# A change to a kernel

A Trainium2 kernel in raw Bass. Each change is traced through the code before it is run; then its result is given, and at the end why.

## The inputs

The reference program's inputs, by name, type and shape:

~~~text
x: float32 [16, 224, 512]
ctx_1024: float32 [16, 750, 512]
ctxb_2048x32: float32 [16, 750, 32]
g_xattn: float32 [1]
g_ffn: float32 [1]
L0_xattn_Wq: float32 [512, 512]
L0_xattn_bq: float32 [512]
L0_xattn_Wk: float32 [512, 512]
L0_xattn_bk: float32 [512]
L0_xattn_Wv: float32 [512, 512]
L0_xattn_bv: float32 [512]
L0_xattn_Wo: float32 [512, 512]
L0_xattn_bo: float32 [512]
L0_ffn_router_w: float32 [512, 16]
L0_ffn_wg_r: float32 [16, 512, 128]
L0_ffn_wu_r: float32 [16, 512, 128]
L0_ffn_wd_r: float32 [16, 128, 512]
L0_ffn_wg_s: float32 [2, 512, 256]
L0_ffn_wu_s: float32 [2, 512, 256]
L0_ffn_wd_s: float32 [2, 256, 512]
~~~

## The kernel

This version passes the check below. Parts that the changes do not touch are left out, as marked.

~~~python
from contextlib import ExitStack
import concourse.bass as bass
from concourse import mybir
F32 = mybir.dt.float32
F32R = mybir.dt.float32r
BF16 = mybir.dt.bfloat16
I32 = mybir.dt.int32
U32 = mybir.dt.uint32
ACT = mybir.ActivationFunctionType
ALU = mybir.AluOpType
AX = mybir.AxisListType
P = 128
B, L, D = 16, 224, 512
S, NF = 750, 32
H, DH = 16, 32
DC = D // P
HC = H // DC
QT, QW = 2, L // 2
KT, KW = 6, S // 6
# ... lines 20 to 24 left out
HALF_N = (512, S - 512)
HALF_K = (376, S - 376)
E_R = 16
TICKS = KT // 2 * HC
PHASES = KT // 2
PIECES = QT * H
ROWS = 3 * DH
SHIFTED = ROWS + 2
LOWEST = -3.4028234e38
# ... lines 34 to 40 stand in the diff
BANKS = 3
ITEMS = len(BODY)
BEFORE = len(SETUP) + len(FIRST) - ITEMS
def place(b, name):
    if not isinstance(b, int):
        return BEFORE + BODY.index(name)
    if b < 0:
        return SETUP.index(name)
    if b == 0:
        return len(SETUP) + FIRST.index(name)
# ... lines 51 to 60 left out
def key_half(name):
    half = "ab".index(name[2])
    return KEYS.index(name), int(name[1]), half * HALF_K[0], HALF_K[half]
def attention_phase(nc, x, ctx_t, ctxb, g_xattn, wq, bq, wk, bk, wv, bv, wo, bo, router_w,
                    x1, xn_rows, xn_cols, logits, ws_gu, ws_d, weights, parts, shared):
    q_dram = nc.dram_tensor("q_parts", (B, DC, HC, 2, DH, L), F32, kind="Internal").ap()
    k_dram = nc.dram_tensor("k_parts", (B, DC, 2, HC, DH, S), F32, kind="Internal").ap()
    energy_dram = nc.dram_tensor("energy", (B, S), F32, kind="Internal").ap()
    gate_dram = nc.dram_tensor("gate", (B, S), F32, kind="Internal").ap()
    es = ExitStack()
    with es:
        def sb(name, shape, dt=F32):
            return es.enter_context(nc.sbuf_tensor(name, shape, dt))
        def ps(name, shape):
            return es.enter_context(nc.psum_tensor(name, shape, F32))
        def sem(name):
            return es.enter_context(nc.semaphore(name))
        wk_hi, wk_lo, wv_hi, wv_lo = (weights[:, i, :].rearrange("p (c n) -> p c n", c=DC) for i in range(4))
        wq_sb = sb("wq_sb", [P, DC, D])
        wo_sb = sb("wo_sb", [P, DC, D])
        with ExitStack() as last_use:
            raw = last_use.enter_context(nc.sbuf_tensor("shared_raw", [P, DC * (2 * MID_S + D)], F32))
        gu_raw = raw[:, 0:DC * 2 * MID_S].rearrange("p (c n) -> p c n", c=DC)
        d_raw = raw[:, DC * 2 * MID_S:].rearrange("p (c n) -> p c n", c=DC)
        ctx_raw = sb("ctx_raw", [P, DC, S])
        ctx_hi = sb("ctx_hi", [P, DC, S], F32R)
        sb("raw_end", [P, DC * (2 * MID_S + D - 2 * S)])
        ctx_lo = parts[:, 0:DC * S].rearrange("p (c s) -> p c s", c=DC)
# ... lines 89 to 94 stand in the diff
        q_stack = sb("q_stack", [P, H, L], F32R)
        v_sb = sb("v_sb", [P, KT, D])
        probs_t = sb("probs_t", [P, 2, HC, 2 * L])
        acc = sb("acc", [P, HC, L])
        x_in = sb("x_in", [QW, QT, D])
        x_res = sb("x_res", [QW, QT, D])
# ... lines 101 to 104 left out
        gate_b = sb("gate_b", [P, S])
        bo_t = sb("bo_t", [P, D])
        ident = sb("ident", [P, P])
        ones_col = sb("ones_col", [P, DH])
        neg_max = sb("neg_max", [QW, 2, HC, QT])
        shift_rows = sb("shift_rows", [HC * QT, 2, QW], F32R)
# ... lines 111 to 129 left out
        pv = ps("pv", [P, 512])
        wk_in = sem("wk_in")
        wv_in = sem("wv_in")
        wq_in = sem("wq_in")
# ... lines 134 to 143 stand in the diff
        gate_ready = sem("gate_ready")
        tanh_ready = sem("tanh_ready")
        bvwo_done = sem("bvwo_done")
        bo_ready = sem("bo_ready")
# ... lines 148 to 165 left out
        ctx_lo_done = [sem(f"ctx_lo_done{r}") for r in range(2)]
        var_ready = sem("var_ready")
        pool_chain = sem("pool_chain")
# ... lines 169 to 194 left out
        KEY_N = len(KEYS)
        NORM_STEPS = 7
        PAIRS = HC // 2
        def stored_before(n, c):
            return n * (DC // 2) + c // 2
        def ticks(b, c, u):
            return b * DC * TICKS + c * TICKS + u
        def phases(b, c, p):
# ... lines 203 to 215 stand in the diff
            def in_register(value):
                return value if isinstance(value, int) else sp.snap(sp.to_reg(value))
            def wait_both(first, first_count, second, second_count):
                first_count, second_count = in_register(first_count), in_register(second_count)
# ... lines 220 to 227 left out
            def reload_raw(n, d):
                sp.wait_ge(ctx_lo_done[d % 2], (n - 1) * 2 + d // 2 + 1)
                load_raw(n, d)
            def load_gate(n):
                sp.dma_start(gate_b[:, :], gate_dram[bass.ds(n, 1), :].broadcast_to([P, S])).then_inc(gate_loaded, 16)
            def store_q(n, i, b):
                sp.wait_ge(proj_read[bank_of(b, f"Q{i}")], turn_of(b, f"Q{i}") + 1)
                for k in range(2):
                    for part, q_sb in enumerate((q_hi, q_lo)):
                        sp.dma_start(q_dram[bass.ds(n, 1), 2 * i + k, :, part, :, :].rearrange("a j p q -> (a j) p q"),
                                     q_sb[:, k, :].bitcast(F32)).then_inc(q_stored, 16)
            def store_k(n, c):
                sp.wait_ge(lo_done, n * KEY_N + KEYS.index(f"K{c}b") + 1)
                for part, k_sb in enumerate((k_hi, k_lo)):
                    sp.dma_start(k_dram[bass.ds(n, 1), c, part, :, :, :].rearrange("a j p s -> (a j p) s"),
                                 k_sb[:, c % 2, :].bitcast(F32)).then_inc(k_stored[c % 2], 16)
            def load_stack(n, c, tiles_done=None):
                tiles_done = None if tiles_done is None else in_register(tiles_done)
                q_landed = in_register(Q_SET * (n * 2 + c // 2 + 1))
                k_landed = in_register(K_SET * (stored_before(n, c) + 1))
                if tiles_done is not None:
                    sp.wait_ge(st_done, tiles_done)
                sp.wait_ge(q_stored, q_landed)
                for rows, w in (((0, 2 * DH), (0, 2)), ((2 * DH, ROWS), (0, 1))):
                    sp.dma_start(q_stack[rows[0]:rows[1], c * HC:(c + 1) * HC, :].bitcast(F32),
                                 q_dram[bass.ds(n, 1), c, :, w[0]:w[1], :, :].rearrange("a j w p q -> (a w p) j q"))\
                        .then_inc(stacked[c], 16)
                sp.wait_ge(k_stored[c % 2], k_landed)
                for row, part in enumerate((0, 0, 1)):
                    sp.dma_start(k_stack[row * DH:(row + 1) * DH, c * HC:(c + 1) * HC, :].bitcast(F32),
                                 k_dram[bass.ds(n, 1), c, part, :, :, :].rearrange("a j p s -> (a p) j s"))\
                        .then_inc(stacked[c], 16)
# ... lines 260 to 271 left out
                sp.dma_start(xn_cols[bass.ds(m, 1), :, :, :].rearrange("a p c q -> p (a c) q"), xn_t[:, :, :])\
                    .then_inc(cols_stored, 16)
            def store_logits(m, b):
# ... lines 275 to 291 stand in the diff
            sp.dma_start(bo_t[:, :], bo.rearrange("(a n) -> a n", a=1).broadcast_to([P, D])).then_inc(tabs_in, 16)
# ... lines 293 to 302 stand in the diff
            def batch(b, first, last):
                n = b + 1
                if not last:
                    if first:
                        sp.wait_ge(proj_done[bank_of(-1, "XT1")], turn_of(-1, "XT1") + 1)
# ... lines 308 to 313 left out
                load_stack(b, 3, None if first else ticks(b, 0, 0))
# ... lines 315 to 320 left out
                if not last:
                    store_q(n, 0, b)
                    store_k(n, 0)
                    load_stack(n, 0, ticks(b, 1, 0))
                if not first:
                    store_rows(b - 1)
                if not last:
                    store_q(n, 1, b)
                    store_k(n, 1)
                    load_stack(n, 1, ticks(b, 2, 0))
                    store_k(n, 2)
                    load_stack(n, 2, ticks(b, 3, 0))
# ... lines 333 to 337 left out
                if not last:
                    store_k(n, 3)
# ... lines 340 to 354 left out
        def _(pool):
            pool.memset(ident[:, :], 0.0).then_inc(consts, 1)
            pool.memset(minus_half[:, :], -0.5).then_inc(consts, 1)
            pool.memset(three_halves[:, :], 1.5).then_inc(consts, 1)
            pool.memset(zeros[:, :], 0.0).then_inc(consts, 1)
            pool.memset(ones_col[:, :], 1.0).then_inc(consts, 1)
            pool.wait_ge(consts, 5)
# ... lines 362 to 368 stand in the diff
            def norm_factor(p, normalized=None):
                def link(ins, n):
                    ins.then_inc(pool_chain, 1)
                    pool.wait_ge(pool_chain, p * NORM_STEPS + n)
# ... lines 373 to 377 left out
                link(nc.gpsimd.tensor_tensor(newton[:, :], newton[:, :], three_halves[0:QW, :], ALU.add), 5)
# ... lines 379 to 382 left out
                nc.gpsimd.tensor_tensor(neg_mean[:, :], zeros[0:QW, :], neg_mean[:, :], ALU.subtract)\
                    .then_inc(factor_ready, 1)
            def ctx_remainder(n, d):
                pool.wait_ge(ctx_hi_done, n * DC + d + 1)
                remainder(ctx_lo[:, d, :], ctx_raw[:, d, :], ctx_hi[:, d, :]).then_inc(ctx_lo_done[d % 2], 1)
            def key_low(n, name):
                s, c, at, w = key_half(name)
                pool.wait_ge(hi_done, n * KEY_N + s + 1)
                remainder(k_lo[:, c % 2, at:at + w], fresh[:, s % 2, 0:w], k_hi[:, c % 2, at:at + w]).then_inc(lo_done, 1)
            def tiles(c, p, pair, k):
                return probs_t[0:KW, (c * PHASES + p) % 2, 2 * pair:2 * pair + 2, k * L:(k + 1) * L]
            def add_first(b, c, pair):
# ... lines 395 to 397 left out
                nc.gpsimd.tensor_tensor(acc[0:KW, 2 * pair:2 * pair + 2, :], tiles(c, 0, pair, 0), tiles(c, 0, pair, 1),
                                        ALU.add).then_inc(added, 1)
            def add_pair(b, c, p, pair):
                both = acc[0:KW, 2 * pair:2 * pair + 2, :]
                pool.wait_ge(exped, ticks(b, c, p * HC + 2 * pair + 2))
                pool.wait_ge(added, phases(b, c, p - 1) * PAIRS + pair + 1)
                nc.gpsimd.tensor_tensor(both, both, tiles(c, p, pair, 0), ALU.add).then_inc(half_added, 1)
# ... lines 405 to 423 stand in the diff
                    add_pair(b - 1, 3, 2, 1)
                add_first(b, 0, 0)
                if not last:
# ... lines 427 to 442 left out
                if not last:
                    key_low(n, "K0a")
                add_pair(b, 1, 2, 0)
                if not last:
                    key_low(n, "K0b")
                add_pair(b, 1, 2, 1)
                add_first(b, 2, 0)
                if not last:
                    key_low(n, "K1a")
                add_first(b, 2, 1)
                if not last:
                    key_low(n, "K1b")
                add_pair(b, 2, 1, 0)
                if not last:
                    key_low(n, "K2a")
                add_pair(b, 2, 1, 1)
                if not last:
                    key_low(n, "K2b")
                add_pair(b, 2, 2, 0)
                if not last:
                    key_low(n, "K3a")
                add_pair(b, 2, 2, 1)
                add_first(b, 3, 0)
                if not last:
                    key_low(n, "K3b")
# ... lines 468 to 471 left out
                nc.gpsimd.tensor_tensor(x_res[:, :, :], x_res[:, :, :],
                                        bo_t[0:QW, :].unsqueeze(1).broadcast_to([QW, QT, D]), ALU.add).then_inc(res_ready, 1)
# ... lines 474 to 477 left out
                batch(b, False, False)
            batch(B - 1, False, True)
            add_pair(B - 1, 3, 2, 1)
# ... lines 481 to 488 stand in the diff
                    act.wait_ge(ctx_used, b * (DC - 1) + d + 1)
                elif b is not None:
                    act.wait_ge(proj_done[bank_of(b, "V5")], turn_of(b, "V5") + 1)
                act.activation(ctx_hi[:, d, :], ctx_raw[:, d, :], ACT.Copy).then_inc(ctx_hi_done, 1)
            def query_high(n, i, b):
                bank = bank_of(b, f"Q{i}")
                act.wait_ge(proj_done[bank], turn_of(b, f"Q{i}") + 1)
                if not (isinstance(n, int) and n == 0 and i == 0):
                    act.wait_ge(q_stored, Q_SET * (n * 2 + i))
                for k in range(2):
                    c = 2 * i + k
                    ins = act.activation(q_hi[:, k, :], proj[bank][:, k * L:(k + 1) * L], ACT.Identity, bias=bq_col[:, c:c + 1])
                ins.then_inc(q_hi_done, 1)
            def key_high(n, name, b):
                s, c, at, w = key_half(name)
                act.wait_ge(proj_read[bank_of(b, name)], turn_of(b, name) + 1)
                if not (isinstance(n, int) and n == 0 and c < 2):
                    act.wait_ge(k_stored[c % 2], K_SET * stored_before(n, c))
                act.activation(k_hi[:, c % 2, at:at + w], fresh[:, s % 2, 0:w], ACT.Copy).then_inc(hi_done, 1)
            def copy_values(n, kt, b):
                bank = bank_of(b, f"V{kt}")
                act.wait_ge(proj_done[bank], turn_of(b, f"V{kt}") + 1)
                if not (isinstance(n, int) and n == 0):
                    act.wait_ge(pv_done, phases(n - 1, DC - 1, kt // 2) + 1)
                act.activation(v_sb[0:KW, kt, :], proj[bank][0:KW, :], ACT.Copy).then_inc(proj_read[bank], 1)
# ... lines 514 to 524 left out
            def exponential(b, c, u):
                act.wait_ge(st_done, ticks(b, c, u) + 1)
                p = u // HC
                if not (isinstance(b, int) and ticks(b, c, u) < 2 * HC):
                    if u % HC == 0:
                        act.wait_ge(pv_done, phases(b, c, p) - 1)
                    if u % 2 == 0:
                        act.wait_ge(added, (phases(b, c, p) - 2) * PAIRS + u % HC // 2 + 1)
                act.activation(probs_t[0:KW, (c * PHASES + p) % 2, u % HC, :], st[u % 2][0:KW, 0:2 * L], ACT.Exp)\
                    .then_inc(exped, 1)
            def shift_high(b, c, body):
# ... lines 536 to 539 left out
                act.activation(shift_rows[:, 0, :], proj[bank][0:HC * QT, 0:QW], ACT.Copy).then_inc(shift_hi_done, 1)
# ... lines 541 to 548 left out
            def place_shift(b, c, body):
                act.wait_ge(proj_read[bank_of(body, f"SH{c}")], turn_of(body, f"SH{c}") + 1)
                if not (isinstance(b, int) and b == 0):
                    act.wait_ge(st_done, ticks(b - 1, c, TICKS))
                for part in range(2):
                    act.dma_start(q_stack[ROWS + part:ROWS + part + 1, c * HC:(c + 1) * HC, :].bitcast(F32)
# ... lines 555 to 584 stand in the diff
                    exponential(b, 0, u)
                    if u == 3:
                        copy_values(b, 4, b)
                    if u == 5:
                        copy_values(b, 5, b)
                    if u == 8:
                        place_shift(b, 1, b)
                    if not last and u in (4, 6, 7, 8):
                        ctx_high(n, (4, 6, 7, 8).index(u), b)
# ... lines 594 to 597 left out
                for u in range(TICKS):
# ... lines 599 to 605 left out
                    if not last and u == 6:
                        query_high(n, 0, b)
                    if u == 7:
                        shift_high(b, 2, b)
                    if not last and u == 7:
                        key_high(n, "K0a", b)
# ... lines 612 to 617 left out
                    if not last and u == 10:
                        key_high(n, "K0b", b)
                for u in range(TICKS):
# ... lines 621 to 623 left out
                    if not last and u == 0:
                        query_high(n, 1, b)
                    if not last and u == 2:
                        key_high(n, "K1a", b)
                    if not last and u == 4:
                        key_high(n, "K1b", b)
                    if not last and u == 6:
                        key_high(n, "K2a", b)
# ... lines 632 to 635 left out
                    if not last and u == 9:
                        key_high(n, "K2b", b)
                    if not last and u == 10:
                        key_high(n, "K3a", b)
                for u in range(TICKS):
# ... lines 641 to 643 left out
                    if not last and u == 1:
                        key_high(n, "K3b", b)
                    if not last and u == 6:
                        copy_values(n, 0, b)
# ... lines 648 to 651 left out
                    if not last and u == 9:
                        copy_values(n, 1, b)
# ... lines 654 to 667 left out
        def _(dve):
            links = [0]
            def link(ins, base=0):
                links[0] += 1
                ins.then_inc(dve_chain, 1)
                dve.wait_ge(dve_chain, base + links[0])
            nc.vector.memset(token[:, 0:1], 0.0).then_inc(cols_stored, PRE["cols_stored"])
            nc.vector.memset(token[:, 1:2], 0.0).then_inc(logits_stored, PRE["logits_stored"])
            def norm_statistics(rows, p, base):
# ... lines 677 to 683 left out
                nc.vector.tensor_scalar(var_eps[:, :], moments[:, :, 1], EPS, None, ALU.add).then_inc(var_ready, 1)
# ... lines 685 to 697 left out
            def add_result(b, t, m):
# ... lines 699 to 702 left out
                nc.vector.scalar_tensor_tensor(x_res[:, t, :], proj[bank][0:QW, :], tanh_g[0:QW, :], x_res[:, t, :],
                                               ALU.mult, ALU.add).then_inc(proj_read[bank], 1)
            def ctx_remainder(n, d):
                dve.wait_ge(ctx_hi_done, n * DC + d + 1)
                nc.vector.tensor_tensor(ctx_lo[:, d, :], ctx_raw[:, d, :], ctx_hi[:, d, :].bitcast(F32), ALU.subtract)\
                    .then_inc(ctx_lo_done[d % 2], 1)
            def shared_low(i):
# ... lines 710 to 712 left out
                nc.vector.tensor_tensor(lo[:, c, :], raw[:, c, :], hi[:, c, :].bitcast(F32), ALU.subtract)\
                    .then_inc(shared_lo, 1)
            def query_low(n, i, b):
                bank = bank_of(b, f"Q{i}")
                dve.wait_ge(q_hi_done, n * 2 + i + 1)
                for k in range(2):
                    c = 2 * i + k
                    ins = nc.vector.scalar_tensor_tensor(q_lo[:, k, :], proj[bank][:, k * L:(k + 1) * L], bq_col[:, c:c + 1],
                                                         q_hi[:, k, :].bitcast(F32), ALU.add, ALU.subtract)
                ins.then_inc(proj_read[bank], 1)
            def gate_keys(n, name, b):
                s, c, at, w = key_half(name)
                bank = bank_of(b, name)
                dve.wait_ge(proj_done[bank], turn_of(b, name) + 1)
                if not (isinstance(n, int) and n == 0 and s < 2):
                    dve.wait_ge(lo_done, n * KEY_N + s - 1)
                if s == 0:
                    dve.wait_ge(gate_loaded, n * 16 + 16)
                nc.vector.scalar_tensor_tensor(fresh[:, s % 2, 0:w], proj[bank][:, 0:w], bk_col[:, c:c + 1],
                                               gate_b[:, at:at + w], ALU.add, ALU.mult).then_inc(proj_read[bank], 1)
            def maximum(b, h, t):
                dve.wait_ge(scored, pieces(b, h, t) + 1)
                nc.vector.tensor_reduce(neg_max[:, h // HC % 2, h % HC, t:t + 1], score[0:QW, 0:S], axis=AX.X, op=ALU.max,
                                        negate=True).then_inc(maxed, 1)
            def next_maximum(b, h, t):
                if h < H:
                    maximum(b, h, t)
                elif not (isinstance(b, int) and b == B - 1):
                    maximum(b + 1, h - H, t)
            def shift_low(b, c, body):
                bank = bank_of(body, f"SH{c}")
                dve.wait_ge(shift_hi_done, b * DC + c + 1)
                nc.vector.tensor_tensor(shift_rows[:, 1, :], proj[bank][0:HC * QT, 0:QW], shift_rows[:, 0, :].bitcast(F32),
                                        ALU.subtract).then_inc(proj_read[bank], 1)
            def normalize_output(b, c, base, body=None):
                dve.wait_ge(summed, b * DC + c + 1)
                if body is not None:
                    dve.wait_ge(proj_done[bank_of(body, "O1")], turn_of(body, "O1") + 1)
                links[0] += 1
                nc.vector.tensor_scalar(pv[:, 0:L], pv[:, 0:L], LOWEST, None, ALU.max).then_inc(dve_chain, 1)
                link(nc.vector.reciprocal(out_t[:, c, :], pv[:, L:2 * L]), base)
# ... lines 754 to 764 stand in the diff
            link(nc.vector.tensor_scalar(e_max[0:B, :], e_max[0:B, :], 1.0 / NF, 1e-8, ALU.mult, ALU.add))
            link(nc.vector.reciprocal(e_rec[0:B, :], e_max[0:B, :]))
            link(nc.vector.tensor_scalar(gate_b[0:B, :], gate_b[0:B, :], 1.0 / NF, e_rec[0:B, :], ALU.mult, ALU.mult))
            link(nc.vector.tensor_scalar(gate_b[0:B, :], gate_b[0:B, :], THRESHOLD, 1.0 - GATE_LOW, ALU.is_gt, ALU.mult))
# ... lines 769 to 791 stand in the diff
            for h in (HC, HC + 1):
                for t in range(QT):
                    maximum(0, h, t)
            setup_links = links[0]
            first_links = [0]
            def batch(b, first, last):
# ... lines 798 to 829 left out
                if not last:
                    gate_keys(n, "K0a", b)
                next_maximum(b, 12, 1)
                shift_low(b, 2, b)
                if not last:
                    query_low(n, 0, b)
                next_maximum(b, 13, 0)
                if not last:
                    gate_keys(n, "K0b", b)
# ... lines 839 to 843 left out
                if not last:
                    query_low(n, 1, b)
                next_maximum(b, 14, 1)
                if not last:
                    gate_keys(n, "K1a", b)
                next_maximum(b, 15, 0)
                if not last:
                    gate_keys(n, "K1b", b)
# ... lines 852 to 857 left out
                if not last:
                    gate_keys(n, "K2a", b)
# ... lines 860 to 900 left out
        def _(pe):
            pe.wait_ge(consts, 6)
# ... lines 903 to 928 left out
            def project_q(i, b, steps):
                name = f"Q{i}"
                bank = take_proj(b, name) if steps[0] == 0 else proj[bank_of(b, name)]
                if steps[0] == 0 and i == 0:
                    for t in range(QT):
                        pe.wait_ge(proj_read[bank_of(b, f"XT{t}")], turn_of(b, f"XT{t}") + 1)
                for step in range(*steps):
                    k, d = divmod(step, DC)
                    c = 2 * i + k
                    ins = nc.tensor.matmul(bank[:, k * L:(k + 1) * L], wq_sb[:, d, c * P:(c + 1) * P], xn_t[:, d, :],
                                           start=(d == 0), stop=(d == DC - 1))
                if steps[1] == 2 * DC:
                    ins.then_inc(proj_done[bank_of(b, name)], 1)
            def project_k(n, name, b, chunks):
                _, c, at, w = key_half(name)
                bank = take_proj(b, name) if chunks[0] == 0 else proj[bank_of(b, name)]
                for d in range(*chunks):
                    if name == "K0a":
                        pe.wait_ge(ctx_lo_done[d % 2], n * 2 + d // 2 + 1)
                    for k, (wp, xp) in enumerate(((wk_hi, ctx_hi), (wk_hi, ctx_lo), (wk_lo, ctx_hi))):
                        ins = nc.tensor.matmul(bank[:, 0:w], wp[:, d, c * P:(c + 1) * P], xp[:, d, at:at + w],
                                               start=(d == 0 and k == 0), stop=(d == DC - 1 and k == 2))
                if chunks[1] == DC:
                    ins.then_inc(proj_done[bank_of(b, name)], 1)
            def project_v(kt, b, chunks):
                name = f"V{kt}"
                bank = take_proj(b, name) if chunks[0] == 0 else proj[bank_of(b, name)]
                for d in range(*chunks):
                    for k, (xp, wp) in enumerate(((ctx_hi, wv_hi), (ctx_hi, wv_lo), (ctx_lo, wv_hi))):
                        ins = nc.tensor.matmul(bank[0:KW, :], xp[:, d, kt * KW:(kt + 1) * KW], wp[:, d, :],
                                               start=(d == 0 and k == 0), stop=(d == DC - 1 and k == 2))
                    if kt == KT - 1 and d < DC - 1:
# ... lines 961 to 973 left out
            def score_rows(b, h, t):
                if h % HC == 0 and t == 0:
                    pe.wait_ge(stacked[h // HC], STACK_SET * (b + 1))
                if not (isinstance(b, int) and pieces(b, h, t) == 0):
                    pe.wait_ge(maxed, pieces(b, h, t))
                at = 0
                for w in HALF_N:
                    ins = nc.tensor.matmul(score[0:QW, at:at + w], q_stack[0:ROWS, h, t * QW:(t + 1) * QW],
                                           k_stack[0:ROWS, h, at:at + w], start=True, stop=True)
                    at += w
                ins.then_inc(scored, 1)
            def next_scores(b, h, t):
                if h < H:
                    score_rows(b, h, t)
                elif not (isinstance(b, int) and b == B - 1):
                    score_rows(b + 1, h - H, t)
            def turn_shift(b, c, body):
                bank = take_proj(body, f"SH{c}")
                pe.wait_ge(maxed, pieces(b, c * HC + HC, 0))
                nc.tensor.transpose(bank[0:HC * QT, 0:QW], neg_max[:, c % 2, :, :].rearrange("q j t -> q (j t)"),
                                    ident[0:QW, 0:QW]).then_inc(proj_done[bank_of(body, f"SH{c}")], 1)
            def score_columns(b, c, u):
# ... lines 996 to 999 left out
                h = c * HC + u % HC
                for k in range(2):
                    kt = u // HC * 2 + k
                    ins = nc.tensor.matmul(st[u % 2][0:KW, k * L:(k + 1) * L], k_stack[0:SHIFTED, h, kt * KW:(kt + 1) * KW],
                                           q_stack[0:SHIFTED, h, :], start=True, stop=True)
                ins.then_inc(st_done, 1)
            def attend(b, c, p):
# ... lines 1007 to 1009 left out
                if c == 0:
                    body = b if p == 2 else -1 if fixed and b == 0 else b - 1
                    for kt in (2 * p, 2 * p + 1):
                        pe.wait_ge(proj_read[bank_of(body, f"V{kt}")], turn_of(body, f"V{kt}") + 1)
                pe.wait_ge(exped, ticks(b, c, p * HC + HC))
                for k in range(2):
                    kt = 2 * p + k
                    for j in range(HC):
                        at = (c * HC + j) * DH
                        ins = nc.tensor.matmul(pv[j * DH:(j + 1) * DH, 0:L], v_sb[0:KW, kt, at:at + DH],
                                               probs_t[0:KW, (c * PHASES + p) % 2, j, k * L:(k + 1) * L],
                                               start=(kt == 0), stop=(kt == KT - 1))
                ins.then_inc(pv_done, 1)
            def sum_up(b, c):
                pe.wait_ge(added, phases(b, c, PHASES) * PAIRS)
                for j in range(HC):
                    ins = nc.tensor.matmul(pv[j * DH:(j + 1) * DH, L:2 * L], ones_col[0:KW, :], acc[0:KW, j, :],
                                           start=True, stop=True)
# ... lines 1028 to 1068 stand in the diff
                score_columns(b, 0, 0)
                next_scores(b, 6, 0)
                project_v(4, b, (0, 2))
# ... lines 1072 to 1097 left out
                turn_shift(b, 1, b)
# ... lines 1099 to 1116 left out
                if not last:
                    turn_x(n, 1, b)
                    project_k(n, "K0a", b, (0, 1))
                score_columns(b, 1, 1)
                if not last:
                    project_k(n, "K0a", b, (1, 2))
                next_scores(b, 10, 1)
                if not last:
                    project_k(n, "K0a", b, (2, 3))
                score_columns(b, 1, 2)
                if not last:
                    project_k(n, "K0a", b, (3, 4))
# ... lines 1129 to 1132 left out
                if not last:
                    project_q(0, b, (0, 3))
                score_columns(b, 1, 4)
                if not last:
                    project_q(0, b, (3, 4))
# ... lines 1138 to 1309 left out
def experts_phase(nc, x1, xn_rows, xn_cols, logits, g_ffn, w_gu, w_d, shared, out):
    y_slots = nc.dram_tensor("y_slots", (SLOT_TILES * P, D), F32, kind="Internal").ap()
    outer = ExitStack()
    with outer:
        def sb(name, shape, dt=F32):
            return outer.enter_context(nc.sbuf_tensor(name, shape, dt))
# ... lines 1316 to 1318 left out
        xc_in = outer.enter_context(nc.semaphore("xc_in"))
        xc_ready = outer.enter_context(nc.semaphore("xc_ready"))
# ... lines 1321 to 1324 left out
        with inner:
            def sbi(name, shape, dt=F32):
                return inner.enter_context(nc.sbuf_tensor(name, shape, dt))
# ... lines 1328 to 1332 left out
            routed_in = inner.enter_context(nc.semaphore("routed_in"))
# ... lines 1334 to 1343 left out
def slot_work(nc):
    with ExitStack() as es:
        def sb(name, shape, dt=F32):
            return es.enter_context(nc.sbuf_tensor(name, shape, dt))
        return {
            "logit": sb("logit", [QW, NTK, E_R]),
            "before": sb("before", [QW, P]),
# ... lines 1351 to 1363 left out
def head_and_slots(nc, x1, xn_cols, logits, g_ffn, w_gu, w_d, shared, gu_sb, d_sb, ident2, routed_in,
                   tanh_g2, weight, slot_i, slot_token, tile_expert, prev_expert, xc, xc_parts, work):
    es = ExitStack()
    with es:
        def sb(name, shape, dt=F32):
            return es.enter_context(nc.sbuf_tensor(name, shape, dt))
        def ps(name):
            return es.enter_context(nc.psum_tensor(name, [P, 512], F32))
        def sem(name):
            return es.enter_context(nc.semaphore(name))
        SC = MID_S // P
        LOADS = 4
        logit, before, ones, slot_iota, slot_iota_h, probs2, picked, any_pick, slot_e, key, run_t, row_hot, in_tile, full = (
            work[name] for name in ("logit", "before", "ones", "slot_iota", "slot_iota_h", "probs2", "picked", "any_pick",
                                    "slot_e", "key", "run_t", "row_hot", "in_tile", "full"))
# ... lines 1379 to 1407 left out
        earlier = ps("earlier")
# ... lines 1409 to 1571 left out
        def _(dve):
            links = [0]
            def link(ins):
                links[0] += 1
                ins.then_inc(chain3, 1)
                dve.wait_ge(chain3, links[0])
# ... lines 1578 to 1590 left out
            def finish(g):
                dve.wait_ge(total_in, 16 * (g + 1))
                for t in range(GT):
                    dve.wait_ge(down_done, GT * g + t + 1)
                    nc.vector.scalar_tensor_tensor(total[:, t, :], down_bank[t][0:QW, :], tanh_g2[0:QW, :], total[:, t, :],
                                                   ALU.mult, ALU.add).then_inc(total_ready, 1)
# ... lines 1597 to 1618 left out
            nc.vector.tensor_tensor(probs2[:, :, :], logit[:, :, :], by_expert(top[:, :]), ALU.subtract).then_inc(shifted, 1)
# ... lines 1620 to 1716 left out
            nc.vector.scalar_tensor_tensor(slot_token[:, :], table[:, 0:SLOT_TILES], float(QW), table_low[:, :],
                                           ALU.mult, ALU.add).then_inc(slots_done, 1)
# ... lines 1719 to 1787 left out
def split_columns(nc, dve, xc, xc_parts, chain, at, xc_ready, chunks=range(DC)):
    high, low = xc_parts[:, 0, :, :], xc_parts[:, 1, :, :]
    ahead = 0
    for n, d in enumerate(chunks):
# ... lines 1792 to 1795 left out
        nc.vector.tensor_tensor(low[:, d, :], xc[:, d, :], high[:, d, :].bitcast(F32), ALU.subtract).then_inc(xc_ready, 1)
def routed_experts(nc, xn_rows, xn_cols, y_slots, gu_sb, d_sb, ident2, slot_token, tile_expert, prev_expert,
                   routed_in, xc, xc_parts, xc_in, xc_ready):
    es = ExitStack()
    with es:
        def sb(name, shape, dt=F32):
            return es.enter_context(nc.sbuf_tensor(name, shape, dt))
        def ps(name):
            return es.enter_context(nc.psum_tensor(name, [P, 512], F32))
        def sem(name):
            return es.enter_context(nc.semaphore(name))
# ... lines 1807 to 1840 left out
        def _(pool):
            pool.memset(spare[:, :], 0.0).then_inc(spare_set, 1)
            pool.wait_ge(spare_set, 1)
            def take_waits(n):
                nc.gpsimd.tensor_tensor(spare[:, n:n + 1], spare[:, 7:8], spare[:, 7:8], ALU.add).then_inc(spare_set, 1)
# ... lines 1846 to 1991 left out
def shared_and_combine(nc, x1, xn_cols, y_slots, shared, tanh_g2, weight, slot_i, xc, xc_parts, xc_in, xc_ready, out):
    es = ExitStack()
    with es:
        def sb(name, shape, dt=F32):
            return es.enter_context(nc.sbuf_tensor(name, shape, dt))
        def ps(name):
            return es.enter_context(nc.psum_tensor(name, [P, 512], F32))
        def sem(name):
            return es.enter_context(nc.semaphore(name))
# ... lines 2001 to 2066 left out
        def _(pool):
            pool.memset(spare2[:, :], 0.0).then_inc(spare_set2, 1)
            pool.wait_ge(spare_set2, 1)
            def take_waits(n):
                nc.gpsimd.tensor_tensor(spare2[:, n:n + 1], spare2[:, 7:8], spare2[:, 7:8], ALU.add).then_inc(spare_set2, 1)
# ... lines 2072 to 2097 left out
        def _(dve):
            links = [0]
            def link(ins, base):
                links[0] += 1
                ins.then_inc(chain4, 1)
                dve.wait_ge(chain4, base + links[0])
            for n, (s, name) in enumerate(((hid_done3, "hid_done3"), (down_done, "down_done"), (bank_read, "bank_read"))):
                nc.vector.memset(free2[:, n:n + 1], 0.0).then_inc(s, PRE4[name])
            def light(l, t):
# ... lines 2107 to 2110 left out
                nc.vector.scalar_tensor_tensor(total_l[:, l, t, :], routed_l[:, l, t, 0, :], weight[:, 0, at:at + 1],
                                               total_l[:, l, t, :], ALU.mult, ALU.add).then_inc(light_chain, 1)
# ... lines 2113 to 2117 left out
            for g in range(HEAVY):
# ... lines 2119 to 2147 left out
                for t in range(GT):
                    dve.wait_ge(routed_used, GT * g + t + 1)
                    dve.wait_ge(down_done, PRE4["down_done"] + GT * g + t + 1)
                    nc.vector.scalar_tensor_tensor(total[:, t, :], down_bank[t][0:QW, :], tanh_g2[0:QW, :], total[:, t, :],
                                                   ALU.mult, ALU.add).then_inc(bank_read, 1)
# ... lines 2153 to 2209 left out
def program(nc, x, ctx_t, ctxb, g_xattn, wq, bq, wk, bk, wv, bv, wo, bo,
# ... lines 2211 to 2216 left out
    with memory:
        weights = memory.enter_context(nc.sbuf_tensor("weights", [P, 4, DC * D], F32R))
# ... lines 2219 to 2229 left out
~~~

## The check

Each version is built for the chip and then run in the instruction-level simulator with its race detector on. The run must end, and the outputs must be finite and agree with the reference within bounds. A version can fail by a data race, a semaphore race, a deadlock, NaN or inf, wrong values, a read of memory that it has not written, or a refusal by the build. The simulator fills memory that was never written with NaN and refuses most reads of bytes that still belong to an earlier tile.

## Change 1, to the kernel above

~~~diff
--- before.py
+++ after.py
@@ -34,7 +34,7 @@
 BODY = ("V4", "V5", "O0", "SH1", "O1", "XT0", "XT1", "K0a", "Q0", "K0b", "SH2", "Q1", "K1a",
         "K1b", "K2a", "K2b", "K3a", "SH3", "K3b", "YT0", "YT1", "LG", "V0", "V1", "SH0", "V2", "V3")
 OF_LAST = ("O0", "O1", "YT0", "YT1", "LG")
-SETUP = ("XT0", "XT1", "K0a", "Q0", "K0b", "Q1", "K1a", "K1b", "K2a", "K2b", "K3a", "K3b", "V0", "V1", "V2", "V3", "SH0")
+SETUP = ("XT0", "XT1", "Q0", "Q1", "K0a", "K0b", "K1a", "K1b", "K2a", "K2b", "K3a", "K3b", "V0", "V1", "V2", "SH0", "V3")
 FIRST = tuple(i for i in BODY if i not in OF_LAST)
 LAST = ("V4", "V5", "O0", "SH1", "O1", "SH2", "SH3", "YT0", "YT1", "LG")
 KEYS = ("K0a", "K0b", "K1a", "K1b", "K2a", "K2b", "K3a", "K3b")
@@ -89,6 +89,8 @@
         fresh = sb("fresh", [P, 2, HALF_K[0]])
         k_hi = sb("k_hi", [P, 2, S], F32R)
         k_lo = sb("k_lo", [P, 2, S], F32R)
+        with ExitStack() as first_use:
+            ctxb_sb = first_use.enter_context(nc.sbuf_tensor("ctxb_sb", [ROWS, B * S * NF // ROWS], F32))
         k_stack = sb("k_stack", [P, H, S], F32R)
         q_hi = sb("q_hi", [P, 2, L], F32R)
         q_lo = sb("q_lo", [P, 2, L], F32R)
@@ -134,10 +136,12 @@
         bias_in = sem("bias_in")
         tabs_in = sem("tabs_in")
         energy_summed = sem("energy_summed")
-        ctxb_in = sem("ctxb_in")
+        ctxb_in = [sem(f"ctxb_in{i}") for i in range(2)]
+        ones_in = sem("ones_in")
         consts = sem("consts")
-        w_hi = sem("w_hi")
-        w_lo = sem("w_lo")
+        wk_lo_done = sem("wk_lo_done")
+        wv_hi_done = sem("wv_hi_done")
+        wv_lo_done = sem("wv_lo_done")
         energy_out = sem("energy_out")
         energy_in = sem("energy_in")
         gate_out = sem("gate_out")
@@ -203,13 +207,15 @@
             return b * DC * PHASES + c * PHASES + p
         def pieces(b, h, t):
             return b * PIECES + h * QT + t
-        flat_v = v_sb[:, :, :].rearrange("p k n -> p (k n)")
         flat_p = probs_t[:, :, :, :].rearrange("p r j q -> p (r j q)")
-        ENERGY_ROWS = B * S * NF // (KT * D)
-        ENERGY_EACH = KT * D // NF
+        ENERGY_ROWS = ROWS
+        ENERGY_EACH = B * S // ENERGY_ROWS
+        ENERGY_HALVES = ((0, ENERGY_EACH // 2), (ENERGY_EACH // 2, ENERGY_EACH))
+        ONES_H = H // 4
         wk_tmp = flat_p[:, 0:DC * D].rearrange("p (c n) -> p c n", c=DC)
         wv_tmp = v_sb[:, 0:DC, :]
         energy_sb = out_t[0:ENERGY_ROWS, 0, 0:ENERGY_EACH]
+        ones_rows = k_stack[ROWS:SHIFTED, :, :].bitcast(F32)
         block = es.enter_context(nc.Block())
         @block.sync
         def _(sp):
@@ -275,17 +281,16 @@
                 sp.wait_ge(proj_read[bank_of(b, "LG")], turn_of(b, "LG") + 1)
                 sp.dma_start(logits[:, bass.ds(m * QT, QT), :], logit_sb[:, :, :]).then_inc(logits_stored, 16)
             load_x(0)
-            sp.dma_start(flat_v[0:ENERGY_ROWS, :],
-                         ctxb.rearrange("b s f -> (b s f)").rearrange("(p k) -> p k", p=ENERGY_ROWS)).then_inc(ctxb_in, 16)
+            ctxb_rows = ctxb.rearrange("b s f -> (b s f)").rearrange("(p k) -> p k", p=ENERGY_ROWS)
+            for i, (start, end) in enumerate(ENERGY_HALVES):
+                sp.dma_start(ctxb_sb[:, start * NF:end * NF], ctxb_rows[:, start * NF:end * NF]).then_inc(ctxb_in[i], 16)
+            sp.dma_start(wq_sb[:, :, :], wq.rearrange("(c p) n -> p c n", p=P)).then_inc(wq_in, 16)
             sp.dma_start(wk_tmp, wk.rearrange("(c p) n -> p c n", p=P)).then_inc(wk_in, 16)
             for d in range(DC):
                 load_raw(0, d)
-            sp.dma_start(wq_sb[:, :, :], wq.rearrange("(c p) n -> p c n", p=P)).then_inc(wq_in, 16)
-            sp.wait_ge(energy_summed, 1)
-            sp.dma_start(energy_dram.rearrange("b s -> (b s)").rearrange("(p k) -> p k", p=ENERGY_ROWS),
-                         energy_sb).then_inc(energy_out, 16)
             sp.dma_start(bq_col[:, :], bq).then_inc(bias_in, 16)
             sp.dma_start(bk_col[:, :], bk).then_inc(bias_in, 16)
+            sp.wait_ge(gate_out, 16)
             sp.dma_start(wv_tmp, wv.rearrange("(c p) n -> p c n", p=P)).then_inc(wv_in, 16)
             sp.dma_start(bv_col[:, :], bv).then_inc(tabs_in, 16)
             sp.dma_start(g_col[:, :], g_xattn.rearrange("(a n) -> a n", a=1).broadcast_to([P, 1])).then_inc(tabs_in, 16)
@@ -293,10 +298,8 @@
             sp.dma_start(rw_sb[:, :, :], router_w.rearrange("(c p) e -> p c e", p=P)).then_inc(tabs_in, 16)
             sp.dma_start(wo_sb[:, :, :], wo.rearrange("(c p) n -> p c n", p=P)).then_inc(tabs_in, 16)
             store_q(0, 0, -1)
-            store_k(0, 0)
-            load_stack(0, 0)
             store_q(0, 1, -1)
-            for c in (1, 2):
+            for c in range(DC - 1):
                 store_k(0, c)
                 load_stack(0, c)
             store_k(0, 3)
@@ -362,7 +365,7 @@
             pool.affine_select(out=ident[:, :], in_=ident[:, :], compare_op=ALU.not_equal, fill=1.0,
                                base=0, pattern=[[-1, P]], channel_multiplier=1).then_inc(consts, 1)
             pool.wait_ge(consts, 6)
-            pool.memset(k_stack[ROWS:SHIFTED, 0:H // 2, :].bitcast(F32), 1.0).then_inc(consts, 1)
+            pool.memset(ones_rows[:, 0:ONES_H, :], 1.0).then_inc(consts, 1)
             pool.wait_ge(consts, 7)
             def remainder(lo, full, hi):
                 return nc.gpsimd.tensor_tensor(lo, full, hi.bitcast(F32), ALU.subtract)
@@ -405,19 +408,15 @@
                 pool.wait_ge(half_added, (b * DC + c) * 2 * PAIRS + (p - 1) * PAIRS + pair + 1)
                 nc.gpsimd.tensor_tensor(both, both, tiles(c, p, pair, 1), ALU.add).then_inc(added, 1)
             norm_factor(0)
-            pool.wait_ge(w_hi, 1)
-            remainder(wk_lo[:, :, :], wk_tmp, wk_hi[:, :, :]).then_inc(w_lo, 1)
             ctx_remainder(0, 0)
             ctx_remainder(0, 2)
-            pool.wait_ge(ctx_lo_done[0], 2)
-            pool.memset(k_stack[ROWS:SHIFTED, H // 2:H, :].bitcast(F32), 1.0).then_inc(consts, 1)
-            pool.wait_ge(consts, 8)
             for i, name in enumerate(KEYS):
                 key_low(0, name)
-                if i == 1:
-                    pool.wait_ge(w_hi, 2)
-                if 1 <= i < 1 + DC:
-                    remainder(wv_lo[:, i - 1, :], wv_tmp[:, i - 1, :], wv_hi[:, i - 1, :]).then_inc(w_lo, 1)
+                if 3 <= i < 3 + DC:
+                    d = i - 3
+                    if d == 0:
+                        pool.wait_ge(wv_hi_done, 1)
+                    remainder(wv_lo[:, d, :], wv_tmp[:, d, :], wv_hi[:, d, :]).then_inc(wv_lo_done, 1)
             def batch(b, first, last):
                 n = b + 1
                 if not first:
@@ -481,8 +480,9 @@
             norm_factor(2 * B - 1)
         @block.scalar
         def _(act):
-            act.wait_ge(energy_out, 16)
-            act.dma_start(gate_b[0:B, :], energy_dram).then_inc(energy_in, 16)
+            act.wait_ge(consts, 7)
+            for i in range(1, 4):
+                act.dma_start(ones_rows[:, i * ONES_H:(i + 1) * ONES_H, :], ones_rows[:, 0:ONES_H, :]).then_inc(ones_in, 16)
             def ctx_high(n, d, b=None):
                 act.wait_ge(raw_in[d], 16 * (n + 1))
                 if b is not None and d < DC - 1:
@@ -555,30 +555,35 @@
                                   .rearrange("r j q -> r (j q)"), shift_rows[:, part, :].bitcast(F32)).then_inc(shift_in, 16)
             normalize(x_in, 0, xn_ready, 0)
             normalize(x_in, 1, xn_ready, 0)
-            ctx_high(0, 0)
-            ctx_high(0, 1)
+            act.wait_ge(energy_summed, 2)
+            act.dma_start(energy_dram.rearrange("b s -> (b s)").rearrange("(p k) -> p k", p=ENERGY_ROWS),
+                          energy_sb).then_inc(energy_out, 16)
             for t in range(QT):
                 copy_turned(-1, f"XT{t}", t)
+            ctx_high(0, 0)
+            act.wait_ge(energy_out, 16)
+            act.dma_start(gate_b[0:B, :], energy_dram).then_inc(energy_in, 16)
+            for d in range(1, DC):
+                ctx_high(0, d)
+            act.wait_ge(bias_in, 32)
+            query_high(0, 0, -1)
             act.wait_ge(gate_ready, 1)
             act.dma_start(gate_dram, gate_b[0:B, :]).then_inc(gate_out, 16)
             act.wait_ge(gate_out, 16)
             act.dma_start(gate_b[:, :], gate_dram[0:1, :].broadcast_to([P, S])).then_inc(gate_loaded, 16)
-            ctx_high(0, 2)
-            ctx_high(0, 3)
-            act.wait_ge(bias_in, 32)
-            key_high(0, "K0a", -1)
-            query_high(0, 0, -1)
-            key_high(0, "K0b", -1)
             query_high(0, 1, -1)
-            key_high(0, "K1a", -1)
+            for name in KEYS[:4]:
+                key_high(0, name, -1)
             act.wait_ge(tabs_in, TABS)
             act.activation(tanh_g[:, :], g_col[:, :], ACT.Tanh).then_inc(tanh_ready, 1)
-            for name in KEYS[3:]:
+            for name in KEYS[4:]:
                 key_high(0, name, -1)
-            for kt in range(4):
+            for kt in range(2):
                 copy_values(0, kt, -1)
             shift_high(0, 0, -1)
             place_shift(0, 0, -1)
+            for kt in (2, 3):
+                copy_values(0, kt, -1)
             def batch(b, first, last):
                 n = b + 1
                 for u in range(TICKS):
@@ -754,11 +759,16 @@
                 nc.vector.scalar_tensor_tensor(out_t[:, c, :], out_t[:, c, :], 0.0, pv[:, 0:L], ALU.max, ALU.mult)\
                     .then_inc(normed, 1)
             input_statistics(0, 0, 0)
-            dve.wait_ge(ctxb_in, 16)
-            nc.vector.tensor_reduce(energy_sb, flat_v[0:ENERGY_ROWS, :].rearrange("p (t f) -> p t f", f=NF),
-                                    axis=AX.X, op=ALU.add, apply_absolute_value=True).then_inc(energy_summed, 1)
+            for i, (start, end) in enumerate(ENERGY_HALVES):
+                dve.wait_ge(ctxb_in[i], 16)
+                nc.vector.tensor_reduce(energy_sb[:, start:end],
+                                        ctxb_sb[:, start * NF:end * NF].rearrange("p (t f) -> p t f", f=NF),
+                                        axis=AX.X, op=ALU.add, apply_absolute_value=True).then_inc(energy_summed, 1)
             dve.wait_ge(wk_in, 16)
-            nc.vector.tensor_copy(wk_hi[:, :, :], wk_tmp).then_inc(w_hi, 1)
+            link(nc.vector.tensor_copy(wk_hi[:, :, :], wk_tmp))
+            for d in range(DC):
+                nc.vector.tensor_tensor(wk_lo[:, d, :], wk_tmp[:, d, :], wk_hi[:, d, :].bitcast(F32), ALU.subtract)\
+                    .then_inc(wk_lo_done, 1)
             ctx_remainder(0, 1)
             dve.wait_ge(energy_in, 16)
             link(nc.vector.tensor_reduce(e_max[0:B, :], gate_b[0:B, :], axis=AX.X, op=ALU.max))
@@ -769,23 +779,27 @@
             nc.vector.tensor_scalar(gate_b[0:B, :], gate_b[0:B, :], GATE_LOW, SCORE_SCALE, ALU.add, ALU.mult)\
                 .then_inc(gate_ready, 1)
             ctx_remainder(0, 3)
+            dve.wait_ge(bias_in, 32)
+            query_low(0, 0, -1)
+            query_low(0, 1, -1)
+            for name in KEYS[:4]:
+                gate_keys(0, name, -1)
             dve.wait_ge(wv_in, 16)
-            nc.vector.tensor_copy(wv_hi[:, :, :], wv_tmp).then_inc(w_hi, 1)
-            dve.wait_ge(bias_in, 32)
-            gate_keys(0, "K0a", -1)
-            query_low(0, 0, -1)
-            gate_keys(0, "K0b", -1)
-            query_low(0, 1, -1)
-            gate_keys(0, "K1a", -1)
-            gate_keys(0, "K1b", -1)
+            nc.vector.tensor_copy(wv_hi[:, :, :], wv_tmp).then_inc(wv_hi_done, 1)
+            gate_keys(0, "K2a", -1)
+            gate_keys(0, "K2b", -1)
             dve.wait_ge(tabs_in, TABS)
             dve.wait_ge(bvwo_done, 1)
             dve.wait_ge(tanh_ready, 1)
             link(nc.vector.tensor_tensor(bo_t[:, :], pv[:, :], bo_t[:, :], ALU.add))
             nc.vector.tensor_scalar(bo_t[:, :], bo_t[:, :], tanh_g[:, :], None, ALU.mult).then_inc(bo_ready, 1)
-            for name in KEYS[4:]:
-                gate_keys(0, name, -1)
-            for h in range(HC):
+            maximum(0, 0, 0)
+            maximum(0, 0, 1)
+            gate_keys(0, "K3a", -1)
+            maximum(0, 1, 0)
+            maximum(0, 1, 1)
+            gate_keys(0, "K3b", -1)
+            for h in range(2, HC):
                 for t in range(QT):
                     maximum(0, h, t)
             shift_low(0, 0, -1)
@@ -1028,41 +1042,46 @@
                 ins.then_inc(summed, 1)
             for t in range(QT):
                 turn_x(0, t, -1)
-            pe.wait_ge(w_lo, 1)
-            project_k(0, "K0a", -1, (0, 4))
             pe.wait_ge(wq_in, 16)
-            project_q(0, -1, (0, 8))
-            project_k(0, "K0b", -1, (0, 4))
-            project_q(1, -1, (0, 8))
+            for i in range(2):
+                project_q(i, -1, (0, 8))
+            for d in range(DC):
+                pe.wait_ge(wk_lo_done, d + 1)
+                project_k(0, "K0a", -1, (d, d + 1))
+            for name in ("K0b", "K1a", "K1b", "K2a", "K2b"):
+                project_k(0, name, -1, (0, 4))
             pe.wait_ge(tabs_in, TABS)
             for i in range(DC):
                 ins = nc.tensor.matmul(pv[:, :], bv_col[:, i:i + 1].broadcast_to([P, P]), wo_sb[:, i, :],
                                        start=(i == 0), stop=(i == DC - 1))
             ins.then_inc(bvwo_done, 1)
-            for name in KEYS[2:]:
-                project_k(0, name, -1, (0, 4))
+            pe.wait_ge(ones_in, 16 * 3)
             score_rows(0, 0, 0)
-            pe.wait_ge(w_lo, 1 + DC)
+            project_k(0, "K3a", -1, (0, 2))
+            score_rows(0, 0, 1)
+            project_k(0, "K3a", -1, (2, 4))
+            score_rows(0, 1, 0)
+            project_k(0, "K3b", -1, (0, 2))
+            score_rows(0, 1, 1)
+            project_k(0, "K3b", -1, (2, 4))
+            score_rows(0, 2, 0)
+            pe.wait_ge(wv_lo_done, DC)
             project_v(0, -1, (0, 2))
-            score_rows(0, 0, 1)
+            score_rows(0, 2, 1)
             project_v(0, -1, (2, 4))
-            score_rows(0, 1, 0)
+            score_rows(0, 3, 0)
             project_v(1, -1, (0, 2))
-            score_rows(0, 1, 1)
+            score_rows(0, 3, 1)
             project_v(1, -1, (2, 4))
-            score_rows(0, 2, 0)
             project_v(2, -1, (0, 2))
-            score_rows(0, 2, 1)
+            turn_shift(0, 0, -1)
             project_v(2, -1, (2, 4))
-            score_rows(0, 3, 0)
+            score_rows(0, 4, 0)
             project_v(3, -1, (0, 2))
-            score_rows(0, 3, 1)
+            score_rows(0, 4, 1)
             project_v(3, -1, (2, 4))
-            turn_shift(0, 0, -1)
-            for h in (4, 5):
-                for t in range(QT):
-                    score_rows(0, h, t)
-            pe.wait_ge(consts, 8)
+            for t in range(QT):
+                score_rows(0, 5, t)
             pe.wait_ge(bo_ready, 1)
             def batch(b, first, last):
                 n = b + 1
~~~

### Trace

**1. Diff, in order.**
- SETUP order: Q0, Q1 ahead of K0a, and SH0 between V2 and V3.
- New `ctxb_sb` [96, 4000] F32, in a stack closed at once, before `k_stack`.
- Semaphores: `ctxb_in` becomes two; `ones_in`, `wk_lo_done`, `wv_hi_done`, `wv_lo_done` are new; `w_hi`, `w_lo` are gone.
- `flat_v` is gone; ENERGY_ROWS 125→96, ENERGY_EACH 96→125, halves (0,62), (62,125); `ones_rows` added.
- SP: ctxb in two DMAs, wq earlier, energy store gone, `gate_out` wait before wv, store_q(0,1) earlier.
- Pool: ones memset over 4 heads; wk remainder and second memset gone; wv remainders at i=3..6.
- ACT: three ones DMAs, energy store, reordered setup.
- DVE: two reductions, wk_hi linked, wk_lo, reordered keys and maxima.
- PE: reordered projections and scores.

**2. Ctxb shapes and space.** B·S·NF = 16·750·32 = 384000, and /96 = 4000 elements, 16000 bytes per partition. ENERGY_EACH = 12000/96 = 125. Halves cover columns 0:1984 and 1984:4000, meeting exactly. `energy_sb` is `out_t[0:96,0,0:125]`, inside L=224. The DRAM view (p k) with p=96, k=125 is row-major over (b s), so the energy order is right. `k_stack` takes 16·750·4 = 48000 bytes and starts where the freed tensor started, in the way `shared_raw` is reused. The temporary adds no footprint.

**3. Does any `k_stack` write meet ctxb data?** The memset and ones DMAs touch partitions 96 and 97; `ctxb_sb` has partitions 0..95. Those do not meet. load_stack(0,0) writes rows 0:96 after `k_stored[0]`. Backward: store_k(0,0) waits `lo_done` 2, then Pool waits `hi_done`, ACT waits `proj_read` of K0a, and gate_keys K0a waits `gate_loaded` 16. That DMA follows `gate_out`, `gate_ready`, `energy_in`, `energy_out` and `act.wait_ge(energy_summed, 2)`. Both reductions therefore finished first.

**4. Ones rows.** Pool reaches `consts` 7 after the memset of heads 0:4. ACT waits 7, then copies heads 4:8, 8:12, 12:16 by `act.dma_start`, 16 each. PE waits `ones_in` 48, the full count of all three, before its first scores and so before any score_columns that reads rows 96:98. Three readers of one source do not conflict. The removed `consts` 8 increment has its waits removed on Pool and PE too.

**5. Bank turns.** New places mod 3:
- bank 0: XT0, Q1, K1a, K2b, V0, SH0
- bank 1: XT1, K0a, K1b, K3a, V1, V3
- bank 2: Q0, K0b, K2a, K3b, V2, then V4 at place 17

PE takes them as XT0, XT1, Q0, Q1, K0a, K0b..K2b, K3a, K3b, V0, V1, V2, SH0, V3. V2 is taken in chunk (0,2), before turn_shift, and finished after it, in another bank. SETUP keeps 17 items, so FIRST and BODY places are unchanged.

**6. Start of setup: a cycle?** ACT waits `energy_summed` 2 before copy_turned. DVE needs only input statistics and ctxb for that. DVE then does wk_hi, wk_lo, and ctx_remainder(0,1), which waits `ctx_hi_done` 2. ACT reaches ctx_high(0,1) after `energy_out` and issues `energy_in` before it. ACT's query_high(0,0) before `gate_ready` needs Q0, which PE makes from wq and XT only; `bias_in` 32 comes from SP DMAs issued before its `gate_out` wait. DVE's path to `gate_ready` does not need query_low. SP's `gate_out` is then met.

**7. Q0/Q1.** query_high(0,1) waits `q_stored` Q_SET, needing store_q(0,0), which needs query_low(0,0) on `q_hi_done` 1. DVE is past `gate_ready` there, so it runs. K0b takes bank 2 after query_low(0,0), K1a bank 0 after query_low(0,1).

**8. Can load_stack(0,0)'s `q_stored` ≥ Q_SET be met by the wrong set?** store_q(0,1) is now issued first, and two DMA sets on one semaphore can mix. Yet store_q(0,1) waits `proj_read` of Q1, done by query_low(0,1) after `q_hi_done` 2, after ACT's own wait for Q_SET. All of the first set had landed before the second was issued. load_stack(0,2) asks 2·Q_SET.

**9. Weight splits.** `link(...)` orders wk_hi before the wk_lo reads; the Trainium skill warns that DVE order alone does not make such a read safe, and this wait supplies it. `setup_links = links[0]` takes in the extra link. PE waits `wk_lo_done` d+1 for each chunk of K0a, all 4 in the end, so later probs_t writes by exponential follow every wk_tmp read. Pool waits `wv_hi_done` 1, after K1b low. PE waits `wv_lo_done` 4 before V0, so copy_values overwrites v_sb only after wv_tmp is read. wv itself now lands in v_sb with no earlier user.

**10. Key pipeline.** gate_keys K1b waits `lo_done` 2; then DVE copies wv_hi, needing only SP past `gate_out`. Pool is at K1b low, then remainder 0. gate_keys K2b waits `lo_done` 4, available before the wv remainder. ACT's tanh needs K1b high and `tabs_in` TABS; keys 0..3 have c<2 and no `k_stored` wait. key_high K2a waits store_k(0,0), key_high K3a waits store_k(0,1); SP issues both in order.

**11. Middle.** score(0,0,0) needs stacked[0]; DVE maximum(0,0,0) gives `maxed` 1, score(0,0,1) follows after K3a half. gate_keys K3a waits `lo_done` 5 (K2a low). Heads 1 and K3b repeat this, with `lo_done` 6. PE then waits `wv_lo_done` 4: Pool reaches d=3 after K3a low, which needs K3a gated, already possible since K3a was projected. No later PE result is needed.

**12. End of setup.** turn_shift waits `maxed` 8; scores of head 3 precede it, and bank 0 needs V0 read by ACT, which comes before shift_high. shift_low follows the eight maxima on DVE; place_shift follows it. V2 and V3 copies come after, V3's bank 1 needing only V1. score(0,4,1) needs `maxed` 9, after shift_low, which needs ACT at shift_high with V0, V1 already copied. `neg_max` index 0 is turned while head 4 writes index 1. The bodies of shift_high and take_proj are partly left out.

**13. Weighing.** No printed line uses `flat_v`, `w_hi` or `w_lo` any longer. The riskiest access is ctxb data lying beneath `k_stack`; `act.wait_ge(energy_summed, 2)` and the gate chain close it. The forecast is that the version passes, with the left-out lines as remaining doubt.

Verdict before the run: it passes the check (chance of passing: 88 in 100).

### Result

The version passed the check. It also gave the right result on a Trainium2 chip.

## Why change 1 passed

A near version failed with a data race:

~~~text
RaceCondition: Serialization hazard (Pool instruction with Q7 core 0 writing SBUF partitions 96-111 then Pool instruction with Q7 core 6 writing SBUF partitions 96-111): the earlier instruction is Pool instruction #12 and engine Pool is only synchronized with Pool instructions through #11 when the current instruction issues; two Q7 cores both reading, or both writing, the same 16 SBUF partitions at the same time can corrupt data and hang the Pool engine (seen on trn2 hardware). Make the Pool engine wait for the earlier instruction's completion before it issues the current one.
Earlier instruction:
[cut]
~~~

From that version to this one:

~~~diff
--- before.py
+++ after.py
@@ -367,4 +367,5 @@
             pool.wait_ge(consts, 6)
             pool.memset(ones_rows[:, 0:ONES_H, :], 1.0).then_inc(consts, 1)
+            pool.wait_ge(consts, 7)
             def remainder(lo, full, hi):
                 return nc.gpsimd.tensor_tensor(lo, full, hi.bitcast(F32), ALU.subtract)
~~~

The narrow place is on Pool, between the changed `pool.memset(ones_rows[:, 0:ONES_H, :], 1.0)` and the next Pool write. `ones_rows` starts at partition 96 (`ROWS` = 3·32), and Q7 cores are counted from the operand's start, so core 0 does this memset. A Pool operand that starts at partition 0 and spans `QW` = 112 partitions reaches 96 to 111 through core 6. In the passing version `pool.wait_ge(consts, 7)` holds Pool until the memset has completed.

The near version lacks just that line. Its message names core 0 writing 96-111, then core 6 writing 96-111, with Pool synchronized only through #11 while the memset is #12. The second instruction is likely the first write in `norm_factor(0)`, whose opening lines are left out. ACT's own `act.wait_ge(consts, 7)` orders the ones DMAs, not Pool. The rule comes from the message; the Trainium skill adds that consecutive Pool instructions are no barrier between the Q7 cores.

The wait stood in the earlier kernel too. The removed second memset had its own `pool.wait_ge(consts, 8)`, and both went together.

The other risk, ctxb data beneath `k_stack`, is closed by `act.wait_ge(energy_summed, 2)` and the gate chain before `load_stack(0, 0)`.

The trace in hindsight. The forecast was right. Steps 3 and 6 carried it: the reuse under `k_stack` and the acyclic path to `gate_out`. There is an omission: step 4 says "Pool reaches `consts` 7 after the memset" but uses it only for ACT and PE. It never asks whether the memset at start 96 and the next Pool write at start 0 put cores 0 and 6 on the same partitions. Step 5 rests on `bank_of`, which is left out, and step 12 on the unseen parts of `shift_high` and `take_proj`. The pass settles those doubts for the simulator, and the right result on the chip covers the run made there.

To carry over. When a Pool memset on a partition slice starting above 0 is added or resized, check that Pool waits for its completion before a Pool instruction with another start partition touches the same 16 partitions, even if the two write different tensors.
